# A change to a kernel

A Trainium2 kernel in Tile for eight cores. Each change is traced through the code before it is run; then its result is given, and at the end why.

## The inputs

From the reference program:

~~~python
kernel_name = 'mk_seq_postln_d2_jaxref_r4_4c2688'
~~~

The reference program's inputs, by name, type and shape, before any split over the cores:

~~~text
L0_attn_x: bfloat16 [2, 1024, 512]
L0_attn_Wk: bfloat16 [512, 512]
L0_attn_Wv: bfloat16 [512, 512]
L0_attn_Wr: bfloat16 [512, 512]
L0_attn_Wo: bfloat16 [512, 512]
L0_attn_time_decay: bfloat16 [16, 32]
L0_attn_time_first: bfloat16 [16, 32]
L0_ffn_SU_ug: bfloat16 [512]
L0_ffn_SU_dp: bfloat16 [2048]
L0_ffn_Wscale_ug: bfloat16 [4096]
L0_ffn_Wscale_dp: bfloat16 [512]
L0_ffn_W_up: bfloat16 [2048, 512]
L0_ffn_W_gate: bfloat16 [2048, 512]
L0_ffn_W_down: bfloat16 [512, 2048]
L1_attn_qkv_w: bfloat16 [1536, 512]
L1_attn_qkv_b: bfloat16 [1536]
L1_attn_out_w: bfloat16 [512, 512]
L1_attn_out_b: bfloat16 [512]
L1_ffn_router_w: bfloat16 [8, 512]
L1_ffn_shared_gate: bfloat16 [352, 512]
L1_ffn_shared_up: bfloat16 [352, 512]
L1_ffn_shared_down: bfloat16 [512, 352]
L1_ffn_w_gate: bfloat16 [8, 352, 512]
L1_ffn_w_up: bfloat16 [8, 352, 512]
L1_ffn_w_down: bfloat16 [8, 512, 352]
~~~

## The kernel

This version passes the check below. Parts that the changes do not touch are left out, as marked.

~~~python
import math
import ml_dtypes
import numpy as np
import concourse.bass as bass
from concourse import mybir
ALL = ("core_a", "core_b", "hbm")
GRP = [list(range(8))]
F32 = mybir.dt.float32
BF = mybir.dt.bfloat16
ACT = mybir.ActivationFunctionType
ALU = mybir.AluOpType
AX = mybir.AxisListType
BFNP = ml_dtypes.bfloat16
def input_shard_spec():
    quad = ("core_b", "hbm")
    return {
        "L0_attn_x": ("core_a", None, None),
        "L0_attn_Wk": (quad, None),
        "L0_attn_Wv": (quad, None),
        "L0_attn_Wr": (quad, None),
        "L0_attn_Wo": (ALL, None),
        "L0_attn_time_decay": (quad, None),
# ... lines 23 to 35 left out
REGION = {"early": 0, "moe": 0, "ffn": 78336, "late": 78336, "ext": 135680, "msg": 135680}
ORDERED = {mybir.EngineType.PE, mybir.EngineType.Activation, mybir.EngineType.DVE}
def _hadamard(n):
    h = np.ones((1, 1), np.float32)
    while h.shape[0] < n:
        h = np.block([[h, h], [h, -h]])
    return h
def _rope_table():
    freqs = np.arange(0, 32, 2, dtype=np.float32) / np.float32(32)
    ang = np.arange(1024, dtype=np.float32)[:, None] * freqs[None, :]
    emb = np.concatenate([np.sin(ang), np.cos(ang)], axis=-1).astype(np.float32)
    return np.ascontiguousarray(np.tile(emb.T, (4, 1)))
def kernel(tc, ins, outs):
    nc = tc.nc
    out = outs[0]
    pid = nc.partition_id()
    h128 = _hadamard(128)
    tri = (np.arange(128)[None, :] >= np.arange(128)[:, None]).astype(np.float32)
    c_const = nc.inline_tensor(
        np.concatenate([np.eye(128, dtype=np.float32), h128, -h128, tri], axis=1).astype(BFNP), name="c_const"
    )
    c_rope = nc.inline_tensor(_rope_table(), name="c_rope")
    sel = np.zeros((9, 8, 396), np.float32)
    for e in range(8):
        sel[e, e, :352] = 0.5
    sel[8, :, 352:] = 0.5
    c_sel = nc.inline_tensor(sel.reshape(9, 3168).astype(BFNP), name="c_sel")
    with (
        tc.sbuf_pool(name="sb", bufs=1) as sb,
        tc.sbuf_pool(name="ov", bufs=1) as ov_pool,
    ):
        def T(shape, dt=BF, name=None):
            return sb.tile(shape, dt, name=name)
        cursor = {}
        def O_(region, shape, dt=BF, name=None, at=None):
            size = int(np.prod(shape[1:])) * (4 if dt == F32 else 2)
            size = (size + 31) // 32 * 32
            base = REGION[region] + (cursor.get(region, 0) if at is None else at)
            if at is None:
                cursor[region] = cursor.get(region, 0) + size
            return ov_pool.tile(shape, dt, name=name, offset=base)
        chain = []
        def bcast(dst, src, pattern, form):
            with tc.collective(replica_groups=GRP, shared_outs=[dst], sems=1, stream=len(chain)) as cc:
                (recv,) = cc.sems
                inc = cc.remote_dma_broadcast_einops(dst, src, remote_sem=recv, **{form: pattern})
                cc.wait_inc(recv, inc, acquire=[dst])
                trig = cc.last_trigger
            if chain:
                tc.add_manual_dep(
                    trig.ins,
                    chain[-1].ins.name,
                    mybir.DependencyInfo(mybir.DependencyClass.NoSync, mybir.DependencyReason.DATA),
                    reason="exchange order",
                )
            chain.append(trig)
        ld = nc.sync.dma_start
        idle = T([128, 512], BF, "idle")
        nc.vector.memset(idle[:], 0.0)
        tdff = T([128, 4], F32, "tdff")
        nc.vector.memset(tdff[:], 0.0)
        nc.scalar.activation(tdff[:, 3:4], tdff[:, 3:4], ACT.Exp)
        consts = T([128, 512], BF, "consts")
        ld(out=consts[:], in_=c_const[:, :])
        ident = consts[:, 0:128]
        had = consts[:, 128:384].rearrange("p (a b) -> p a b", a=2)
        tri_t = consts[:, 384:512]
        wkvr = O_("early", [128, 3, 512], BF, "wkvr")
        ld(out=wkvr[:, 0, :], in_=ins["L0_attn_Wk"][:, :])
        x_at = cursor["early"]
        x = O_("early", [128, 8, 512], BF, "x")
        xv = ins["L0_attn_x"][0].rearrange("(n p) h -> p n h", p=128)
        for n in range(2):
            ld(out=x[:, 2 * n : 2 * n + 2, :], in_=xv[:, 2 * n : 2 * n + 2, :])
        tdf = T([128, 2], BF, "tdf")
        ld(out=tdf[:, 0:1], in_=ins["L0_attn_time_decay"].rearrange("h (s o) -> (h s) o", o=1))
        ld(out=tdf[:, 1:2], in_=ins["L0_attn_time_first"].rearrange("h (s o) -> (h s) o", o=1))
        ld(out=wkvr[:, 1, :], in_=ins["L0_attn_Wv"][:, :])
        ld(out=wkvr[:, 2, :], in_=ins["L0_attn_Wr"][:, :])
        for n in range(2, 4):
            ld(out=x[:, 2 * n : 2 * n + 2, :], in_=xv[:, 2 * n : 2 * n + 2, :])
        wo_r = O_("early", [64, 512], BF, "wo_r")
        ld(out=wo_r[:], in_=ins["L0_attn_Wo"][:, :])
        gu_r = O_("early", [128, 2, 2, 512], BF, "gu_r")
        for g, k in enumerate(("L0_ffn_W_gate", "L0_ffn_W_up")):
            ld(out=gu_r[:, g, :, :], in_=ins[k].rearrange("(a p) h -> p a h", p=128))
        wd_r = O_("early", [64, 2048], BF, "wd_r")
        ld(out=wd_r[:], in_=ins["L0_ffn_W_down"][:, :])
        moe_r = [O_("ffn", [88, 4, 512], BF, f"moe_r{g}", at=(48 + 4 * g) * 1024) for g in range(2)]
        moe_h = O_("ext", [44, 2, 512], BF, "moe_h")
        for g, (wk, sk) in enumerate((("L1_ffn_w_gate", "L1_ffn_shared_gate"), ("L1_ffn_w_up", "L1_ffn_shared_up"))):
            ld(out=moe_r[g][:], in_=ins[wk][0].rearrange("(a p) h -> p a h", p=88))
            ld(out=moe_h[:, g, :], in_=ins[sk][:, :])
        qkv_r = O_("ext", [64, 3, 512], BF, "qkv_r")
        ld(
            out=qkv_r[:],
            in_=ins["L1_attn_qkv_w"].rearrange("(a p) h -> p a h", p=512)[bass.ds(pid * 64, 64), :, :],
        )
        md_r = O_("ext", [64, 8, 396], BF, "md_r")
        ld(out=md_r[:, :, 0:352], in_=ins["L1_ffn_w_down"].rearrange("e h i -> h e i"))
        ld(out=md_r[:, :, 352:396], in_=ins["L1_ffn_shared_down"].rearrange("h (e i) -> h e i", e=8))
        vecs = T([52, 128], BF, "vecs")
        ld(out=vecs[48:52, :], in_=ins["L0_ffn_SU_ug"].rearrange("(n p) -> n p", p=128))
        ld(out=vecs[0:32, :], in_=ins["L0_ffn_Wscale_ug"].rearrange("(n p) -> n p", p=128))
        ld(out=vecs[32:48, :], in_=ins["L0_ffn_SU_dp"].rearrange("(n p) -> n p", p=128))
        wsdp = T([64, 1], BF, "wsdp")
        ld(out=wsdp[:], in_=ins["L0_ffn_Wscale_dp"].rearrange("(n o) -> n o", o=1))
        ow_r = O_("ext", [64, 512], BF, "ow_r")
        ld(out=ow_r[:], in_=ins["L1_attn_out_w"][:, :])
        rt_r = T([8, 512], BF, "rt_r")
        ld(out=rt_r[:], in_=ins["L1_ffn_router_w"][:, :])
        xres = O_("early", [128, 2, 512], BF, "xres")
        ld(
            out=xres[:], in_=ins["L0_attn_x"][0, bass.ds((pid % 4) * 256, 256), :].rearrange("(t p) h -> p t h", p=128)
        )
        rope = T([128, 256], F32, "rope")
        ld(out=rope[:], in_=c_rope[:, bass.ds((pid % 4) * 256, 256)])
        rows = T([128, 1024], BF, "rows")
        nc.gpsimd.memset(rows[:], 0.0)
        ld(out=rows[0:1, 0:512], in_=ins["L1_attn_qkv_b"][1024:1536].rearrange("(o n) -> o n", o=1))
        ld(out=rows[0:1, 512:1024], in_=ins["L1_attn_out_b"].rearrange("(o n) -> o n", o=1))
        brow = T([128, 128], BF, "brow")
        nc.gpsimd.memset(brow[:], 0.0)
        for a in range(2):
            ld(
                out=brow[0:8, a * 64 : a * 64 + 64],
                in_=ins["L1_attn_qkv_b"][a * 512 : a * 512 + 512].rearrange("(s d) -> s d", s=8),
            )
        ones = T([128, 128], BF, "ones")
        nc.gpsimd.memset(ones[:], 1.0)
        eps5 = T([128, 1], F32, "eps5")
        nc.gpsimd.memset(eps5[:], 1e-5)
        eps6 = T([128, 1], F32, "eps6")
        nc.gpsimd.memset(eps6[:], 1e-6)
        with tc.manual_schedule(engines=ORDERED), tc.psum_pool(name="psA", bufs=1) as psA:
            def bank(dt=F32, name="bk"):
                if dt == F32:
                    return psA.tile([128, 512], F32, name=name, tag="bk", bufs=8)
                return psA.tile([128, 1024], BF, name=name, tag="bk", bufs=8)
            def V_(out, in_):
                nc.vector.tensor_copy(out, in_)
            def A_(out, in_):
                nc.scalar.copy(out, in_)
            def keep_busy(dst, n):
                for _ in range(n):
                    nc.tensor.matmul(dst, idle[:, 0:128], idle[:], start=True, stop=True)
            keep_busy(bank(F32, "warm")[:], 7)
            wT = O_("early", [128, 3, 4, 128], BF, "wT")
            xT = O_("early", [128, 4, 1024], BF, "xT")
            rw = O_("early", [128, 2, 4, 256], BF, "rw")
            wt_s = O_("early", [128, 1024], F32, "wt_s")
            wv_s = O_("early", [128, 1024], F32, "wv_s")
            den = O_("early", [128, 1024], F32, "den")
            num = O_("early", [128, 1024], F32, "num")
            th = O_("early", [128, 1024], BF, "th")
            gu_s = O_("early", [128, 2, 2, 4, 128], BF, "gu_s")
            def prep_w(n, cp):
                pt = bank(BF, "ptw")
                for k in range(4):
                    nc.tensor.transpose(pt[:, k * 128 : (k + 1) * 128], wkvr[:, n, k * 128 : (k + 1) * 128], ident)
                cp(wT[:, n].rearrange("p k o -> p (k o)"), pt[:, 0:512])
            def prep_x(n0, cp):
                pt = bank(BF, "ptx")
                for j in range(2):
                    for k in range(4):
                        nc.tensor.transpose(
                            pt[:, (k * 2 + j) * 128 : (k * 2 + j + 1) * 128],
                            x[:, n0 + j, k * 128 : (k + 1) * 128],
                            ident,
                        )
                cp(xT[:, :, n0 * 128 : n0 * 128 + 256], pt[:].rearrange("p (k j) -> p k j", k=4))
            e10 = float(np.exp(np.float32(10.0)))
            em10 = float(np.exp(np.float32(-10.0)))
            rv = rw[:, 0].rearrange("p q f -> p (q f)")
            rv2 = rw[:, 1].rearrange("p q f -> p (q f)")
            def proj(half, n):
                sl = slice(half * 512, half * 512 + 512)
                pk = bank(F32, f"p{n}")
                for k in range(4):
                    nc.tensor.matmul(pk[:], wT[:, n, k, :], xT[:, k, sl], start=(k == 0), stop=(k == 3))
                if n == 0:
                    nc.scalar.activation(wt_s[:, sl], pk[:], ACT.Exp)
                if n == 2:
                    nc.scalar.activation(th[:, sl], pk[:], ACT.Tanh, scale=0.5)
                return pk
            def mixa(half, pv):
                sl = slice(half * 512, half * 512 + 512)
                nc.vector.tensor_tensor(wv_s[:, sl], wt_s[:, sl], pv[:], ALU.mult)
            def mixb_den(half):
                sl = slice(half * 512, half * 512 + 512)
                nc.vector.tensor_scalar(wt_s[:, sl], wt_s[:, sl], em10, e10, ALU.max, ALU.min)
                if half == 0:
                    nc.vector.tensor_scalar(wt_s[:, 0:1], wt_s[:, 0:1], tdff[:, 1:2], None, ALU.mult)
                dec = tdff[:, 0:1].to_broadcast([128, 512])
                i0 = 0.0 if half == 0 else den[:, 511:512]
                nc.vector.tensor_tensor_scan(den[:, sl], dec, wt_s[:, sl], i0, ALU.mult, ALU.add)
            def mixb_num(half):
                sl = slice(half * 512, half * 512 + 512)
                dec = tdff[:, 0:1].to_broadcast([128, 512])
                i1 = 0.0 if half == 0 else num[:, 511:512]
                nc.vector.tensor_tensor_scan(num[:, sl], dec, wv_s[:, sl], i1, ALU.mult, ALU.add)
            def inv(half):
                sl = slice(half * 512, half * 512 + 512)
                nc.scalar.activation(den[:, sl], den[:, sl], ACT.Ln, bias=eps6[:])
                nc.scalar.activation(den[:, sl], den[:, sl], ACT.Exp, scale=-1.0)
            def gated(half):
                sl = slice(half * 512, half * 512 + 512)
                nc.vector.tensor_tensor(wv_s[:, sl], num[:, sl], den[:, sl], ALU.mult)
                nc.vector.scalar_tensor_tensor(rv[:, sl], th[:, sl], 1.0, wv_s[:, sl], ALU.add, ALU.mult)
                (nc.gpsimd, nc.vector)[half].tensor_copy(rv2[:, sl], rv[:, sl])
            prep_w(0, V_)
            prep_x(0, V_)
            nc.scalar.activation(tdff[:, 2:3], tdf[:, 0:1], ACT.Exp)
            nc.scalar.activation(tdff[:, 0:1], tdff[:, 2:3], ACT.Exp, scale=-1.0)
            nc.scalar.activation(tdff[:, 1:2], tdf[:, 1:2], ACT.Exp)
            prep_x(2, A_)
            prep_w(1, V_)
            prep_w(2, V_)
            proj(0, 0)
            pv0 = proj(0, 1)
            mixb_den(0)
            prep_x(4, A_)
            prep_x(6, V_)
            proj(0, 2)
            mixa(0, pv0)
            mixb_num(0)
            h4 = _hadamard(4)
            def gu_t(kk, cp):
                pt = bank(BF, "ptgu")
                for k2 in range(2):
                    k = 2 * kk + k2
                    for g in range(2):
                        for hf in range(2):
                            c0 = (k2 * 4 + g * 2 + hf) * 128
                            nc.tensor.transpose(pt[:, c0 : c0 + 128], gu_r[:, g, hf, k * 128 : (k + 1) * 128], ident)
                for k2 in range(2):
                    cp(
                        gu_s[:, :, :, 2 * kk + k2, :].rearrange("p h g i -> p g h i"),
                        pt[:, k2 * 512 : k2 * 512 + 512].rearrange("p (g h i) -> p g h i", g=2, h=2),
                    )
            proj(1, 0)
            wo_s = O_("early", [128, 4, 64], BF, "wo_s")
            pt = bank(BF, "ptwo")
            for k in range(4):
                nc.tensor.transpose(pt[:, k * 64 : (k + 1) * 64], wo_r[:, k * 128 : (k + 1) * 128], ident[0:64, 0:64])
            nc.scalar.activation(wo_s[:].rearrange("p k o -> p (k o)"), pt[:, 0:256], ACT.Copy, scale=0.5)
            WO = O_("early", [128, 8, 256], BF, "WO")
            bcast(WO[:], wo_s[:].rearrange("p k o -> p (k o)"), "R p f -> S p R f", "repeat")
            proj(1, 2)
            nc.scalar.preload_act_table_set("natural_log_exp_and_others")
            pv1 = proj(1, 1)
            mixb_den(1)
            mixa(1, pv1)
            mixb_num(1)
            inv(0)
            inv(1)
            gu_t(0, A_)
            gu_t(1, A_)
            gated(0)
            gated(1)
            RWD = O_("early", [128, 8, 256], BF, "RWD")
            bcast(RWD[:], rw[:].rearrange("p a q f -> p (a q) f"), "R p S f -> S p R f", "rearrange")
            GU = [O_("ffn", [128, 8, 1024], BF, f"GU{hf}") for hf in range(2)]
            for hf in range(2):
                bcast(GU[hf][:], gu_s[:, hf].rearrange("p g k i -> p (g k i)"), "R p f -> S p R f", "repeat")
            wrm = bank(F32, "warm")
            keep_busy(wrm[:], 2)
            ptwd = bank(BF, "ptwd")
            for j in range(16):
                nc.tensor.transpose(ptwd[:, j * 64 : (j + 1) * 64], wd_r[:, j * 128 : (j + 1) * 128], ident[0:64, 0:64])
            ptq = bank(BF, "ptq")
            for k in range(4):
                for a in range(3):
                    c0 = k * 192 + a * 64
                    nc.tensor.transpose(ptq[:, c0 : c0 + 64], qkv_r[:, a, k * 128 : (k + 1) * 128], ident[0:64, 0:64])
                c0 = 768 + k * 64
                nc.tensor.transpose(ptq[:, c0 : c0 + 64], ow_r[:, k * 128 : (k + 1) * 128], ident[0:64, 0:64])
            ptv = bank(BF, "ptv")
            nc.tensor.transpose(ptv[:, 0:52], vecs[0:52, :], ident[0:52, 0:52])
            vT = T([128, 52], F32, "vT")
            su_ug = T([128, 4], F32, "su_ug")
            rtT = T([128, 4, 8], BF, "rtT")
            for k in range(4):
                nc.tensor.transpose(ptv[:, 64 + k * 8 : 72 + k * 8], rt_r[:, k * 128 : (k + 1) * 128], ident[0:8, 0:8])
            def moe_t(g, kk, pt):
                for k2 in range(2):
                    ks = slice((kk * 2 + k2) * 128, (kk * 2 + k2 + 1) * 128)
                    for a in range(4):
                        c0 = k2 * 400 + a * 88
                        nc.tensor.transpose(pt[:, c0 : c0 + 88], moe_r[g][:, a, ks], ident[0:88, 0:88])
                    c0 = k2 * 400 + 352
                    nc.tensor.transpose(pt[:, c0 : c0 + 44], moe_h[:, g, ks], ident[0:44, 0:44])
                return pt
            mg_s = [T([128, 4, 396], BF, f"mg_s{g}") for g in range(2)]
            def moe_c(g, kk, pt, cp):
                cp(
                    mg_s[g][:, 2 * kk : 2 * kk + 2, :],
                    pt[:, 0:800].rearrange("p (k i) -> p k i", k=2)[:, :, 0:396],
                )
            ptm = [moe_t(0, kk, bank(BF, "ptm")) for kk in range(2)]
            keep_busy(wrm[:], 7)
            A_(vT[:], ptv[:, 0:52])
            A_(su_ug[:], ptv[:, 48:52])
            A_(rtT[:].rearrange("p k e -> p (k e)"), ptv[:, 64:96])
            wdT = O_("early", [128, 1024], BF, "wdT")
            A_(wdT[:], ptwd[:])
            wsf = T([64, 1], F32, "wsf")
            nc.vector.tensor_scalar(wsf[:], wsdp[:], 1.0 / math.sqrt(2048.0), None, ALU.mult)
            diag = T([64, 64], F32, "diag")
            nc.vector.tensor_scalar(diag[:], ident[0:64, 0:64], wsf[:, 0:1], None, ALU.mult)
            onesf = T([64, 128], F32, "onesf")
            nc.gpsimd.memset(onesf[:], 1.0)
            qkv_s = T([128, 4, 192], BF, "qkv_s")
            ow_s = T([128, 4, 64], BF, "ow_s")
            A_(qkv_s[:].rearrange("p k i -> p (k i)"), ptq[:, 0:768])
            A_(ow_s[:].rearrange("p k o -> p (k o)"), ptq[:, 768:1024])
            moe_c(0, 0, ptm[0], A_)
            moe_c(0, 1, ptm[1], V_)
        with tc.manual_schedule(engines=ORDERED), tc.psum_pool(name="psB", bufs=1, reuse_waits="tile") as ps:
            def big(name="big"):
                return ps.tile([128, 2, 512], F32, name=name, tag="big", bufs=2)
            def sm(dt=F32, name="sm"):
                if dt == F32:
                    return ps.tile([128, 512], F32, name=name, tag="sm", bufs=2)
                return ps.tile([128, 1024], BF, name=name, tag="sm", bufs=2)
            def accum(t, name):
                return ps.tile([128, 512], F32, name=name, tag=f"acc{t}", bufs=1)
            def ln_stats(pre):
                st = sb.tile([128, 6], F32, name="lnst", tag="lnst", bufs=2)
                mv = sb.tile([128, 8], F32, name="lnmv", tag="lnmv", bufs=2)
                nc.vector.bn_stats(st[:], pre)
                nc.vector.bn_aggr(mv[:, 0:2], st[:])
                return mv
            def rstd_dve(mv):
                v, y0, a, y1 = mv[:, 4:5], mv[:, 5:6], mv[:, 6:7], mv[:, 7:8]
                nc.vector.tensor_scalar(v, mv[:, 1:2], 1e-5, 256.0, ALU.add, ALU.mult)
                nc.vector.tensor_scalar(
                    y0.bitcast(mybir.dt.int32), v.bitcast(mybir.dt.int32), -0.5, float(0x5F3759DF), ALU.mult, ALU.add
                )
                nc.vector.scalar_tensor_tensor(a, y0, v, y0, ALU.mult, ALU.mult)
                nc.vector.scalar_tensor_tensor(y1, a, 3.0, y0, ALU.subtract, ALU.mult)
                nc.vector.scalar_tensor_tensor(a, y1, v, y1, ALU.mult, ALU.mult)
                nc.vector.scalar_tensor_tensor(mv[:, 2:3], a, 12.0, y1, ALU.subtract, ALU.mult)
            def rstd_act(mv):
                nc.scalar.activation(mv[:, 4:5], mv[:, 1:2], ACT.Ln, bias=eps5[:])
                nc.scalar.activation(mv[:, 2:3], mv[:, 4:5], ACT.Exp, scale=-0.5)
            def ln_apply(mv, pre, dst_bf):
                nc.vector.tensor_scalar(dst_bf, pre, mv[:, 0:1], mv[:, 2:3], ALU.subtract, ALU.mult)
            def ln_f32(mv, pre, dst_f32):
                nc.vector.scalar_tensor_tensor(mv[:, 3:4], mv[:, 0:1], -1.0, mv[:, 2:3], ALU.mult, ALU.mult)
                nc.scalar.activation(dst_f32, pre, ACT.Identity, bias=mv[:, 3:4], scale=mv[:, 2:3])
            def xb_tile(name):
                return sb.tile([128, 512], BF, name=name, tag="xb", bufs=2)
            def transpose_tokens(src, name):
                dst = sb.tile([128, 4, 128], BF, name=name + "T", tag="xTt", bufs=4)
                pt = sm(BF, "pt" + name)
                for k in range(4):
                    nc.tensor.transpose(pt[:, k * 128 : (k + 1) * 128], src[:, k * 128 : (k + 1) * 128], ident)
                nc.vector.tensor_copy(dst[:].rearrange("p k j -> p (k j)"), pt[:, 0:512])
                return dst
            pre = [T([128, 512], F32, f"pre{t}") for t in range(2)]
            x1 = [T([128, 512], F32, f"x1_{t}") for t in range(2)]
            x2 = [T([128, 512], F32, f"x2_{t}") for t in range(2)]
            rbase = (pid // 4) * 4
            WOv = WO[:].rearrange("p r (k o) -> p k r o", k=4)
            def wo_mm():
                po = [sm(F32, "po") for t in range(2)]
                for t in range(2):
                    nc.tensor.matmul(po[t][:], ident, xres[:, t, :], start=True, stop=False)
                for t in range(2):
                    for k in range(4):
                        nc.tensor.matmul(
                            po[t][:],
                            RWD[:, bass.ds(rbase + k, 1), t * 128 : (t + 1) * 128].rearrange("p o f -> p (o f)"),
                            WOv[:, k],
                            start=False,
                            stop=(k == 3),
                        )
                return po
            x1T = [None, None]
            QKV = T([128, 4, 8, 192], BF, "QKV")
            OW = T([128, 8, 256], BF, "OW")
            order = [(hf, R) for hf in range(2) for R in range(8)]
            hT = [[None] * 4, [None] * 4]
            acc = [None, None]
            def ffn_up(t, j):
                if (t, j) == (1, 3):
                    pgu = [sm(F32, "pg")[:], sm(F32, "pu")[:]]
                else:
                    pgu = big("pgu")
                    pgu = [pgu[:, g, :] for g in range(2)]
                sil = [sb.tile([128, 128], BF, name="sil", tag="sil", bufs=12) for m in range(4)]
                hT[t][j] = O_("ffn", [128, 4, 128], BF, f"hT{t}{j}", at=48 * 1024 + (t * 4 + j) * 1024)
                for m in range(4):
                    hf, R = order[4 * j + m]
                    W = GU[hf][:, R].rearrange("p (g k i) -> p g k i", g=2, k=4)
# ... lines 432 to 440 left out
                for m in range(4):
                    hf, R = order[4 * j + m]
                    ia = 2 * R + hf
                    nc.scalar.activation(
                        sil[m][:], pgu[0][:, m * 128 : (m + 1) * 128], ACT.Silu, scale=vT[:, 16 + ia : 17 + ia]
                    )
                for m in range(4):
# ... lines 448 to 457 left out
            def ffn_down(t, j):
                if j == 0:
                    acc[t] = accum(t, f"acc{t}")
                for n in range(4 * j, 4 * j + 4):
                    hf, R = order[n]
                    nc.tensor.matmul(acc[t][:], hT[t][j][:, n % 4, :], WDv[:, 2 * R + hf], start=(n == 0), stop=(n == 15))
            def ffn_ln(t):
                nc.vector.tensor_tensor(pre[t][:], acc[t][:], x1[t][:], ALU.add)
                x2b = xb_tile("x2b")
                mv = ln_stats(pre[t][:])
                (rstd_dve, rstd_act)[t](mv)
                ln_apply(mv, pre[t][:], x2b[:])
                return x2b, mv
            qkv_ps = [None, None]
            def qkv_bias(t):
                pq, pvp = big("pq"), accum(t, "pvp")
                for half in range(2):
                    nc.tensor.matmul(
                        pq[:, half],
                        brow[:],
                        ident[:, half * 4 : half * 4 + 4].unsqueeze(2).to_broadcast([128, 4, 128]),
                        start=True,
                        stop=False,
                    )
                nc.tensor.matmul(pvp[:], ones[:], rows[:, 0:512], start=True, stop=False)
                qkv_ps[t] = (pq, pvp)
            def qkv(t, x2T):
# ... lines 485 to 487 left out
                for half in range(2):
                    for s4 in range(4):
                        S = half * 4 + s4
                        dst = pq[:, half, s4 * 128 : (s4 + 1) * 128]
                        for k in range(4):
                            nc.tensor.matmul(dst, QKV[:, k, S, 0:128], x2T[:, k, :], start=False, stop=(k == 3 and s4 == 3))
                    for s0, ns in ((0, 4),):
                        nc.vector.tensor_tensor(
                            qk_s[t][:, half * 4 + s0 : half * 4 + s0 + ns, 0:128],
                            pq[:, half, s0 * 128 : (s0 + ns) * 128].rearrange("p (s f) -> p s f", s=ns),
                            rope[:, t * 128 : (t + 1) * 128].unsqueeze(1).to_broadcast([128, ns, 128]),
                            ALU.mult,
                        )
                    if half == 0:
                        for k in range(4):
                            nc.tensor.matmul(pvp[:], x2T[:, k, :], QKV[:, k, :, 128:192], start=False, stop=(k == 3))
                nc.scalar.copy(v34[:, :, :, 0:32], pvp[:].rearrange("p (s h d) -> p s h d", s=8, h=2))
                bcast(QKM[t][:], qk_s[t][:], "R p S f -> S p R f", "rearrange")
            def had_t(src):
                signed = sb.tile([128, 4, 128], BF, name="x1sT", tag="xTt", bufs=4)
                pt = ps.tile([128, 1024], BF, name="ptx1", tag="acc0", bufs=1)
                for k in range(4):
                    nc.tensor.transpose(pt[:, k * 128 : (k + 1) * 128], src[:, k * 128 : (k + 1) * 128], ident)
                for k in range(4):
                    nc.vector.tensor_scalar(
                        signed[:, k, :], pt[:, k * 128 : (k + 1) * 128], su_ug[:, k : k + 1], None, ALU.mult
                    )
                return signed
            def had_mm(signed):
                ph = ps.tile([128, 512], F32, name="ph", tag="acc1", bufs=1)
# ... lines 518 to 523 left out
                dst = sb.tile([128, 4, 128], BF, name="x1T", tag="xTt", bufs=4)
                nc.scalar.activation(
                    dst[:].rearrange("p k j -> p (k j)"), ph[:], ACT.Copy, scale=1.0 / math.sqrt(512.0)
                )
                return dst
            wdv = wdT[:].rearrange("p (ah f) -> p ah f", ah=4)
            bt0 = O_("early", [128, 16, 64], F32, "bt0", at=x_at)
            bt1 = O_("early", [128, 16, 64], F32, "bt1", at=x_at + 4096)
            pdt = []
            def wd_mm(ap):
                if ap == 0:
                    pdt.append(big("pd"))
                for u in range(2):
                    for a2 in range(4):
                        s = 0 if h4[ap * 2 + u, a2] > 0 else 1
                        nc.tensor.matmul(
                            pdt[0][:, ap, u * 256 : (u + 1) * 256], had[:, s, :], wdv[:, a2, :], start=(a2 == 0), stop=(a2 == 3)
                        )
            def wd_scale(ap):
                nc.vector.tensor_tensor(
                    bt0[:, ap * 8 : ap * 8 + 8, :],
                    pdt[0][:, ap].rearrange("p (j o) -> p j o", o=64),
                    wsB[:].unsqueeze(1).to_broadcast([128, 8, 64]),
                    ALU.mult,
                )
            wd_s = O_("early", [128, 16, 64], BF, "wd_s")
            def wd_stage(s, cur, nxt):
                d = 1 << s
                cv = cur[:].rearrange("p (n two d) o -> p n two d o", two=2, d=d)
                nv = nxt[:].rearrange("p (n two d) o -> p n two d o", two=2, d=d)
                nc.vector.tensor_tensor(nv[:, :, 0], cv[:, :, 0], cv[:, :, 1], ALU.add)
                nc.vector.tensor_tensor(nv[:, :, 1], cv[:, :, 0], cv[:, :, 1], ALU.subtract)
            po0, po1 = wo_mm()
# ... lines 557 to 559 left out
            md_s = T([128, 25, 64], BF, "md_s")
            nc.gpsimd.memset(md_s[:, 24, :], 0.0)
            mdf = md_r[:].rearrange("p e i -> p (e i)")
            def md_prep():
                pt = big("ptmd")[:].bitcast(BF).rearrange("p a f -> p (a f)")
                for b in range(25):
                    w = min(128, 3168 - b * 128)
                    nc.tensor.transpose(pt[0:w, b * 64 : (b + 1) * 64], mdf[:, b * 128 : b * 128 + w], ident[0:64, 0:64])
                return pt
            def md_copy(pt):
                nc.scalar.copy(md_s[:, 0:24, :].rearrange("p b o -> p (b o)"), pt[:, 0:1536])
                nc.scalar.copy(md_s[0:96, 24, :], pt[0:96, 1536:1600])
# ... lines 572 to 577 left out
            rstd_act(mv1)
            A_(wsB[:], pb[:, 0:64])
            nc.scalar.preload_act_table_set("silu_and_others")
            wsu = T([128, 16], F32, "wsu")
            nc.vector.tensor_tensor(wsu[:], vT[:, 0:16], vT[:, 32:48], ALU.mult)
# ... lines 583 to 595 left out
            WD = O_("ffn", [128, 8, 1024], BF, "WD")
# ... lines 597 to 600 left out
            MG = [O_("moe", [128, 4, 8, 396], BF, f"MG{g}") for g in range(2)]
# ... lines 602 to 607 left out
            x1T[1] = had_mm(sg1)
            moe_c(1, 0, pt0, A_)
            ffn_down(0, 0)
            pt0 = moe_t(1, 1, sm(BF, "ptm")[:])
            moe_c(1, 1, pt0, A_)
            ffn_up(1, 0)
            for j in range(1, 4):
# ... lines 615 to 622 left out
            QKM = [O_("msg", [128, 8, 196], BF, f"QKM{t}") for t in range(2)]
            qk_s = [O_("msg", [128, 8, 196], BF, f"qk_s{t}") for t in range(2)]
            qkv_bias(0)
            qkv(0, x2T0)
            kT = [O_("late", [64, 8, 128], BF, f"kT{t}", at=t * 2048) for t in range(2)]
            def k_rows(t):
                for b in range(2):
                    nc.vector.tensor_copy(kT[t][:, b * 4 : b * 4 + 4, :], QKM[t][64:128, b * 4 : b * 4 + 4, 0:128])
# ... lines 631 to 634 left out
            BANKS = (
# ... lines 636 to 639 left out
            for t in range(2):
                for n, bk in enumerate(BANKS[t]):
# ... lines 642 to 646 left out
                    assert c == 512
            o_s = [O_("late", [128, 8, 2, 32], BF, f"o_s{t}", at=24 * 1024 + t * 1024) for t in range(2)]
            O = [O_("late", [128, 8, 64], BF, f"O{t}", at=26 * 1024 + t * 1024) for t in range(2)]
            def mask_tile(t, n, Pn):
                if t == 0 and n == 1:
                    diag = Pn[:].rearrange("p h (c f) -> p h c f", f=128)[:, :, 0:4:3, :]
                    nc.vector.tensor_tensor(
                        diag, diag, tri_t.unsqueeze(1).unsqueeze(1).to_broadcast([128, 2, 2, 128]), ALU.mult
                    )
                elif n < 3 + t:
                    diag = Pn[:, :, 0:128]
                    nc.vector.tensor_tensor(diag, diag, tri_t.unsqueeze(1).to_broadcast([128, 2, 128]), ALU.mult)
            def score_tile(t, b, n, P, mask=True):
# ... lines 660 to 662 left out
                for j, s0 in BANKS[t][n]:
                    w = (4 - s0) * 128
                    for h in range(2):
                        hp = slice(h * 32, h * 32 + 32)
                        nc.tensor.matmul(
                            pss[:, h, c : c + w],
# ... lines 669 to 674 left out
                    c += w
                Pn = O_("late", [128, 2, 512], BF, f"P{u}{n}", at=4096 + (u % 2) * 10240 + n * 2048)
                nc.scalar.activation(Pn[:], pss[:], ACT.Exp, scale=sc)
                P.append(Pn)
                if mask:
# ... lines 680 to 693 left out
            def normalise(t, b, pvt):
                pv = pvt[:, 0:272].rearrange("p (s h d) -> p s h d", s=4, h=2)
                rec = sb.tile([128, 4, 2], F32, name="rec", tag="rec", bufs=2)
                nc.vector.reciprocal(rec[:], pv[:, :, :, 32])
                in_lo = sb.tile([128, 8], F32, name="in_lo", tag="in_lo", bufs=2)
# ... lines 699 to 709 left out
            def count_rows(t):
                pct = sm(F32, "pct")
                nc.tensor.matmul(pct[0:1, 0:16], ones[:, 0:1], in_rng[t][:], start=True, stop=True)
                with nc.allow_low_precision("a count up to 2048 is exact"):
                    nc.vector.tensor_reduce(count[t][:], pct[0:1, 0:16], AX.X, ALU.add)
            def exact_attention(t):
                good = nc.values_load(
# ... lines 717 to 720 left out
                with tc.If(good < 2048):
                    L = 36 * 1024 + 512
                    neg = O_("late", [128, 2, 128], BF, f"neg{t}", at=L)
                    kA = O_("late", [64, 2, 4, 128], BF, f"kA{t}", at=L + 512)
                    qA = O_("late", [64, 512], BF, f"qA{t}", at=L + 2560)
                    Pj = O_("late", [128, 8, 512], BF, f"Pj{t}", at=L + 3584)
                    oA = O_("late", [33, 512], BF, f"oA{t}", at=L + 11776)
                    st = O_("late", [128, 8], F32, f"st{t}", at=L + 12800)
                    nm = O_("late", [128, 4], BF, f"nm{t}", at=L + 12832)
                    rc = O_("late", [128, 4], F32, f"rc{t}", at=L + 12864)
                    nc.vector.tensor_tensor(neg[:, 0, :], tri_t, ident, ALU.subtract)
                    nc.vector.tensor_scalar(neg[:, 0, :], neg[:, 0, :], -1e30, None, ALU.mult)
# ... lines 733 to 737 left out
                    for b in range(2):
                        for h in range(2):
                            hp = slice(h * 32, h * 32 + 32)
                            for s in range(4):
                                pss = [accum(par, "psq") for par in range(2)]
# ... lines 743 to 753 left out
                                dg = pss[t][:, s * 128 : s * 128 + 128]
                                nc.vector.tensor_tensor(dg, dg, neg[:, 0, :], ALU.add)
                                for par, w in ((0, (s + 1) * 128), (1, (s + t) * 128)):
                                    if w:
# ... lines 758 to 772 left out
                            for j, s0 in js:
# ... lines 774 to 777 left out
                                if j % 2 == t:
                                    dg = pss[:, s0 * 128 : s0 * 128 + 128]
                                    nc.vector.tensor_tensor(dg, dg, neg[:, 1, :], ALU.add)
                                nc.scalar.activation(Pj[:, j, s0 * 128 : 512], pss[:, s0 * 128 : 512], ACT.Exp, scale=sc)
                            pv = sm(F32, "pvk")
                            for j, s0 in js:
# ... lines 784 to 802 left out
            def o_exchange(t):
                bcast(O[t][:], o_s[t][:].rearrange("p s h d -> p s (h d)"), "R p S d -> S p R d", "rearrange")
# ... lines 805 to 807 left out
            def out_mm_a(t, oT):
                po2 = sm(F32, "po2")
                nc.tensor.matmul(po2[:], ones[:], rows[:, 512:1024], start=True, stop=False)
                for k in range(2):
                    nc.tensor.matmul(po2[:], oT[:, k, :], OWv[:, k], start=False, stop=False)
                return po2
            def out_mm_b(t, oT, po2):
                for k in range(2, 4):
                    nc.tensor.matmul(po2[:], oT[:, k, :], OWv[:, k], start=False, stop=(k == 3))
            def out_mm(t, oT):
                po2 = out_mm_a(t, oT)
                out_mm_b(t, oT, po2)
                return po2
            def out_ln(t, po2):
                nc.vector.tensor_tensor(pre[t][:], po2[:], x2[t][:], ALU.add)
                x3b = xb_tile("x3b")
                mv = ln_stats(pre[t][:])
                (rstd_act, rstd_dve)[t](mv)
                ln_apply(mv, pre[t][:], x3b[:])
                return x3b, mv
            sel_t = O_("late", [128, 3168], BF, "sel_t", at=30 * 1024)
            nc.gpsimd.memset(sel_t[:], 0.0)
            ld(out=sel_t[0:9, :], in_=c_sel[:, :])
            combT = [T([128, 128], BF, f"combT{t}") for t in range(2)]
            for t in range(2):
                nc.gpsimd.memset(combT[t][:], 1.0)
            def router_mm(t):
                plg = sm(F32, "plg")
                for k in range(4):
                    nc.tensor.matmul(plg[:, 0:8], x3T[t][:, k, :], rtT[:, k, :], start=(k == 0), stop=(k == 3))
                return plg
            def router(t, plg):
                lg = sb.tile([128, 8], F32, name="lg", tag="lg", bufs=2)
                m8 = sb.tile([128, 8], F32, name="m8", tag="m8", bufs=2)
                ex = sb.tile([128, 10], F32, name="ex", tag="ex", bufs=2)
                mk = sb.tile([128, 8], F32, name="mk", tag="mk", bufs=2)
                comb = sb.tile([128, 8], BF, name="comb", tag="comb", bufs=2)
                nc.vector.tensor_copy(lg[:], plg[:, 0:8])
                nc.vector.max(m8[:], lg[:])
                nc.vector.tensor_scalar(ex[:, 9:10], m8[:, 0:1], -1.0, None, ALU.mult)
                nc.scalar.activation(ex[:, 0:8], lg[:], ACT.Exp, bias=ex[:, 9:10], accum_out=ex[:, 8:9])
                nc.vector.reciprocal(ex[:, 8:9], ex[:, 8:9])
                nc.vector.scalar_tensor_tensor(mk[:], lg[:], m8[:, 1:2], ex[:, 0:8], ALU.is_ge, ALU.mult)
                nc.vector.tensor_scalar(comb[:], mk[:], ex[:, 8:9], None, ALU.mult)
                return comb
            def comb_rows(t, comb):
                pt = sm(BF, "ptc")
                nc.tensor.transpose(pt[0:8, 0:128], comb[:], ident)
                nc.vector.tensor_copy(combT[t][0:8, :], pt[0:8, 0:128])
            hE = [O_("late", [128, 26, 128], BF, f"hE{t}", at=4096 + t * 10240) for t in range(2)]
            MD = [O_("moe", [128, 8, n * 64], BF, f"MD{n}") for n in (12, 13)]
            MDv = [MD[i][:].rearrange("p r (b o) -> p b r o", o=64) for i in range(2)]
            G = [MG[g][:].rearrange("p k r i -> p k (r i)") for g in range(2)]
            accE = [None, None]
            def moe_mm(t, j, mid=None):
# ... lines 863 to 878 left out
                tg = sb.tile([128, 512], BF, name="tg", tag="tg", bufs=3)
                nc.scalar.activation(tg[0:w, 0:n], pgu[0:w, 0, 0:n], ACT.Tanh, scale=0.5)
                return bs, w, n, pgu, tg
            def moe_gate(t, j, state):
                bs, w, n, pgu, tg = state
                pc = sm(F32, "pc")
                for m, b in enumerate(bs):
                    nc.tensor.matmul(
                        pc[0:w, m * 128 : (m + 1) * 128], sel_t[:, b * 128 : b * 128 + w], combT[t][:], start=True, stop=True
                    )
                nc.vector.scalar_tensor_tensor(tg[0:w, 0:n], tg[0:w, 0:n], 1.0, pc[0:w, 0:n], ALU.add, ALU.mult)
                nc.vector.tensor_tensor(
                    hE[t][0:w, 4 * j : 4 * j + len(bs), :].rearrange("p b f -> p (b f)"),
# ... lines 892 to 895 left out
            def moe_up(t, j):
                moe_gate(t, j, moe_mm(t, j))
            def moe_down(t, j):
                if j == 0:
                    accE[t] = accum(t, f"accE{t}")
                for b in range(4 * j, min(4 * j + 4, 25)):
                    w = min(128, 3168 - b * 128)
                    nc.tensor.matmul(accE[t][:], hE[t][0:w, b, :], MDv[b // 12 if b < 24 else 1][0:w, b - 12 if b >= 12 else b], start=(b == 0), stop=(b == 24))
            ov = out.rearrange("b (r t p) h -> t p (b r) h", t=2, p=128)
            def finish_a(t):
                nc.vector.scalar_tensor_tensor(pre[t][:], x3[t][:], 2.0, accE[t][:], ALU.mult, ALU.add)
                return ln_stats(pre[t][:])
            def finish_b(t, mv):
                (rstd_dve, rstd_act)[t](mv)
                y = xb_tile("y")
                parts = 1 + t
                w = 512 // parts
                for c in range(parts):
                    cs = slice(c * w, c * w + w)
                    ln_apply(mv, pre[t][:, cs], y[:, cs])
                    Y = O_("late", [128, 8, w], BF, f"Y{t}{c}", at=(20 * 1024 + 768, c * 4096)[t])
                    bcast(Y[:], y[:, cs], "R p f -> S p R f", "repeat")
                    for r in range(0, 8, 4):
                        nc.sync.dma_start(out=ov[t][:, r : r + 4, cs], in_=Y[:, r : r + 4, :])
# ... lines 920 to 922 left out
            def S_(u, n, mask=True):
                score_tile(*units[u], n, Ps[u], mask)
            def M_(u, n):
                mask_tile(units[u][0], n, Ps[u][n])
            def V_rows(u, rows_, norm=True):
                for s in rows_:
                    if s == 0:
                        pvt[u] = accum(u % 2, "pvt")
                    value_rows(*units[u], Ps[u], pvt[u], s)
                if 3 in rows_ and norm:
                    normalise(*units[u], pvt[u])
            nc.scalar.preload_act_table_set("natural_log_exp_and_others")
            keep_busy(accum(0, "warm")[:], 3)
            ffn_down(1, 3)
# ... lines 937 to 983 left out
            V_rows(2, (2,))
            nc.vector.tensor_tensor(pre[0][:], po2[:], x2[0][:], ALU.add)
            x3b = xb_tile("x3b")
            mv0 = ln_stats(pre[0][:])
            rstd_dve(mv0)
            nc.scalar.preload_act_table_set("exp_and_others")
            V_rows(2, (3,))
            ln_apply(mv0, pre[0][:], x3b[:])
# ... lines 992 to 1029 left out
            for j in range(2, 7):
                moe_up(1, j)
                moe_down(1, j - 1)
            nc.scalar.preload_act_table_set("natural_log_exp_and_others")
            moe_down(1, 6)
            finish_b(1, finish_a(1))
~~~

## The check

Each version is built for the chip and then run in the instruction-level simulator with its race detector on. The run must end, and the outputs must be finite and agree with the reference within bounds. A version can fail by a data race, a semaphore race, a deadlock, NaN or inf, wrong values, a read of memory that it has not written, or a refusal by the build. The simulator fills memory that was never written with NaN and refuses most reads of bytes that still belong to an earlier tile. Tile gives a tile its slot at its first write; tiles of one tag take their slots in the order in which the code first writes them, while other ready work may be reordered; a deadlock over slots is found when the kernel is built. The race detector takes semaphore waits and drains, with what follows from them, as order. Queue order serves between TensorE's matmuls and transposes, except in the row-tile case below; on another engine it does not order a compute instruction's write after an earlier compute instruction's read, whatever the distance. It also counts as data races, when nothing orders them, two engines on one PSUM bank and 32-partition quadrant, reads included; two matmuls from different row tiles of one tiling mode into one bank and quadrant; and two Pool instructions in which different Q7 cores both read or both write the same 16 partitions, the cores being counted from each operand's start partition. A wait on an engine's compute instruction covers its earlier compute instructions. Most reads of SBUF or PSUM bytes last written under another tensor's name are refused, padding included.

## Change 1, to the kernel above

~~~diff
--- before.py
+++ after.py
@@ -167,6 +167,8 @@
         nc.gpsimd.memset(eps5[:], 1e-5)
         eps6 = T([128, 1], F32, "eps6")
         nc.gpsimd.memset(eps6[:], 1e-6)
+        one1 = T([128, 1], F32, "one1")
+        nc.gpsimd.memset(one1[:], 1.0)
         with tc.manual_schedule(engines=ORDERED), tc.psum_pool(name="psA", bufs=1) as psA:
             def bank(dt=F32, name="bk"):
                 if dt == F32:
@@ -187,7 +189,8 @@
             wv_s = O_("early", [128, 1024], F32, "wv_s")
             den = O_("early", [128, 1024], F32, "den")
             num = O_("early", [128, 1024], F32, "num")
-            th = O_("early", [128, 1024], BF, "th")
+            den_l = O_("ffn", [128, 1024], F32, "den_l", at=0)
+            th = O_("early", [128, 1024], F32, "th")
             gu_s = O_("early", [128, 2, 2, 4, 128], BF, "gu_s")
             def prep_w(n, cp):
                 pt = bank(BF, "ptw")
@@ -216,7 +219,7 @@
                 if n == 0:
                     nc.scalar.activation(wt_s[:, sl], pk[:], ACT.Exp)
                 if n == 2:
-                    nc.scalar.activation(th[:, sl], pk[:], ACT.Tanh, scale=0.5)
+                    nc.scalar.activation(th[:, sl], pk[:], ACT.Exp, scale=-1.0)
                 return pk
             def mixa(half, pv):
                 sl = slice(half * 512, half * 512 + 512)
@@ -234,15 +237,23 @@
                 dec = tdff[:, 0:1].to_broadcast([128, 512])
                 i1 = 0.0 if half == 0 else num[:, 511:512]
                 nc.vector.tensor_tensor_scan(num[:, sl], dec, wv_s[:, sl], i1, ALU.mult, ALU.add)
+            def ln_r(half):
+                sl = slice(half * 512, half * 512 + 512)
+                nc.scalar.activation(th[:, sl], th[:, sl], ACT.Ln, bias=one1[:])
+            def ln_den(half):
+                sl = slice(half * 512, half * 512 + 512)
+                nc.scalar.activation(den_l[:, sl], den[:, sl], ACT.Ln, bias=eps6[:])
+            def ln_sum(half, eng):
+                sl = slice(half * 512, half * 512 + 512)
+                eng.scalar_tensor_tensor(th[:, sl], th[:, sl], 88.0, den_l[:, sl], ALU.min, ALU.add)
             def inv(half):
                 sl = slice(half * 512, half * 512 + 512)
-                nc.scalar.activation(den[:, sl], den[:, sl], ACT.Ln, bias=eps6[:])
-                nc.scalar.activation(den[:, sl], den[:, sl], ACT.Exp, scale=-1.0)
+                nc.scalar.activation(th[:, sl], th[:, sl], ACT.Exp, scale=-1.0)
             def gated(half):
                 sl = slice(half * 512, half * 512 + 512)
-                nc.vector.tensor_tensor(wv_s[:, sl], num[:, sl], den[:, sl], ALU.mult)
-                nc.vector.scalar_tensor_tensor(rv[:, sl], th[:, sl], 1.0, wv_s[:, sl], ALU.add, ALU.mult)
+                nc.vector.tensor_tensor(rv[:, sl], num[:, sl], th[:, sl], ALU.mult)
                 (nc.gpsimd, nc.vector)[half].tensor_copy(rv2[:, sl], rv[:, sl])
+            nc.scalar.preload_act_table_set("natural_log_exp_and_others")
             prep_w(0, V_)
             prep_x(0, V_)
             nc.scalar.activation(tdff[:, 2:3], tdf[:, 0:1], ACT.Exp)
@@ -253,10 +264,11 @@
             prep_w(2, V_)
             proj(0, 0)
             pv0 = proj(0, 1)
+            prep_x(4, V_)
+            prep_x(6, A_)
             mixb_den(0)
-            prep_x(4, A_)
-            prep_x(6, V_)
             proj(0, 2)
+            ln_r(0)
             mixa(0, pv0)
             mixb_num(0)
             h4 = _hadamard(4)
@@ -274,25 +286,29 @@
                         pt[:, k2 * 512 : k2 * 512 + 512].rearrange("p (g h i) -> p g h i", g=2, h=2),
                     )
             proj(1, 0)
+            ln_den(0)
+            ln_sum(0, nc.gpsimd)
             wo_s = O_("early", [128, 4, 64], BF, "wo_s")
             pt = bank(BF, "ptwo")
             for k in range(4):
                 nc.tensor.transpose(pt[:, k * 64 : (k + 1) * 64], wo_r[:, k * 128 : (k + 1) * 128], ident[0:64, 0:64])
-            nc.scalar.activation(wo_s[:].rearrange("p k o -> p (k o)"), pt[:, 0:256], ACT.Copy, scale=0.5)
+            A_(wo_s[:].rearrange("p k o -> p (k o)"), pt[:, 0:256])
             WO = O_("early", [128, 8, 256], BF, "WO")
             bcast(WO[:], wo_s[:].rearrange("p k o -> p (k o)"), "R p f -> S p R f", "repeat")
             proj(1, 2)
-            nc.scalar.preload_act_table_set("natural_log_exp_and_others")
+            ln_r(1)
+            inv(0)
             pv1 = proj(1, 1)
             mixb_den(1)
+            ln_den(1)
             mixa(1, pv1)
+            ln_sum(1, nc.vector)
+            gated(0)
             mixb_num(1)
-            inv(0)
             inv(1)
+            gated(1)
             gu_t(0, A_)
             gu_t(1, A_)
-            gated(0)
-            gated(1)
             RWD = O_("early", [128, 8, 256], BF, "RWD")
             bcast(RWD[:], rw[:].rearrange("p a q f -> p (a q) f"), "R p S f -> S p R f", "rearrange")
             GU = [O_("ffn", [128, 8, 1024], BF, f"GU{hf}") for hf in range(2)]
~~~

### Trace

1. Hunks in order.
 - New `one1`, [128,1] F32 in pool `sb`, memset by Pool.
 - New `den_l`, [128,1024] F32 in region "ffn" at 0. `th` goes from BF to F32.
 - `proj` n==2: `Tanh, scale=0.5` becomes `Exp, scale=-1.0` into `th`.
 - New `ln_r`, `ln_den`, `ln_sum`. `inv` shrinks to one Exp over `th`; `gated` shrinks to one multiply and the copy. A table preload moves to the front.
 - `prep_x(4, V_)` and `prep_x(6, A_)` swap copy engines and move ahead of `mixb_den(0)`; `ln_r(0)` is added.
 - `ln_den(0)`, `ln_sum(0, nc.gpsimd)` are added; the `wo_s` scale of 0.5 goes; `inv`, `gated`, `gu_t` are reordered.

2. Does "early" still fit below 78336? Printed sums: wkvr 3072, x 8192 (11264), wo_r 1024 (12288), gu_r 4096 (16384), wd_r 4096 (20480), xres 2048 (22528), wT 3072 (25600), xT 8192 (33792), rw 4096 (37888), wt_s, wv_s, den, num 16384 (54272), th now 4096 (58368), gu_s 4096 (62464), wo_s 512 (62976), WO 4096 (67072), RWD 4096 (71168), wdT 2048 (73216), wd_s 2048 (75264). `bt0` and `bt1` use `at=x_at`=3072 and cover 3072 to 11264, exactly x. The printed tiles leave 3072 bytes. Later omitted lines could allocate more, which cannot be settled. `one1` adds one small padded tile in `sb`.

3. What does `den_l` overlap? It occupies 78336 to 82432. `at=0` leaves the cursor alone, so `GU0` still starts at 78336 and overlaps it. `moe_r0` starts at 78336+49152, clear of it. `GU0` is written remotely, so the question is whether a peer may write before this core's `ln_sum` has read `den_l`. `bcast` declares `shared_outs=[dst]`, so the destination is a tracked tile; `GU` is created after the last `ln_sum(1, nc.vector)`, and its slot needs the release of `den_l`, which depends on all its accessors. MG over "early" uses the same declared-output path. The readers of `den_l` wait for nothing that comes from GU, so the release cannot be circular.

4. Is the arithmetic the same? Old: (tanh(p/2)+1) * num / (den+eps) = 2 * sigmoid(p) * num/(den+eps), then Wo halved. New: th = exp(-p); `ln_r` gives ln(1+exp(-p)); `ln_sum` adds ln(den+1e-6); `inv` gives exp(-sum) = sigmoid(p)/(den+eps). `gated` multiplies by num, and Wo is now copied unscaled. The factors of two cancel exactly. F32 `th` matters because the sum goes through exp; it is F32.

5. Can a non-finite value arise? exp(-p) overflows only for p below about -88, and `min 88.0` comes only after Ln. Input scales are not printed; such a projection of the normal inputs is unlikely. `den` is a sum of positive terms: `wt_s` is clamped to at least exp(-10), the first column times a positive exponential, plus 1e-6 in the Ln. The log stays finite. exp(-99) at worst is tiny, not NaN.

6. Who writes before each read? `proj(0,2)` writes `th[:,0:512]`, `ln_r(0)` rewrites it, `ln_den(0)` writes `den_l[:,0:512]` after the scan in `mixb_den(0)`, then `ln_sum(0)` reads both. Half 1 writes columns 512 to 1023 likewise. `i0 = den[:, 511:512]` for half 1 reads the raw scan; `den` is no longer overwritten by `inv`, so that is right. The bias `one1` is written by Pool at the start. In-place use has identical element positions.

7. Is `ln_sum(0, nc.gpsimd)` legal? Its operands `th` and `den_l` are both SBUF, F32, start partition 0; the immediate is 88.0. The Trainium skill's GPSIMD page denies PSUM only and says elementwise work is slower there; it does not list this exact instruction, so a small doubt stays. Core k handles its own 16 partitions. Its consumer `inv(0)` is on ACT, ordered by a generated semaphore. The later Pool copy of `rv` to `rv2` has other bytes. `ln_sum(1)` on VectorE has two SBUF inputs both at partition 0, so the quadrant clause is not met.

8. PSUM slots of tag "bk", 8: warm, ptw(0), ptx(0), ptx(2), ptw(1), ptw(2), pk00, pv0 fill them. Tile 9, ptx(4), takes warm's slot, which no reader holds. Tile 10, ptx(6), takes ptw(0)'s, copied by VectorE. Tile 11, pk02, takes ptx(0)'s. pk10 takes ptx(2)'s, ptwo takes ptw(1)'s, pk12 takes ptw(2)'s, pv1 takes pk00's after the Exp. `mixa(0)` frees pv0's; gu_t(0), gu_t(1) and the next warm take slots freed earlier. Every release lies earlier in the written order.

9. Do the ordered queues form a cycle? ACT: Exp of pk02, `ln_r(0)`, Exp of pk10, `ln_den(0)` (needs VectorE `mixb_den(0)`), `wo_s`, Exp of pk12, `ln_r(1)`, `inv(0)` (needs Pool `ln_sum(0)`), `ln_den(1)` (needs `mixb_den(1)`), `inv(1)`, gu copies. VectorE: `mixb_den(0)`, `mixa(0)`, `mixb_num(0)`, `mixb_den(1)`, `mixa(1)`, `ln_sum(1)` (needs `ln_den(1)`), `gated(0)` (needs `inv(0)`), `mixb_num(1)`, `gated(1)`. Each wait points backwards. The gu copies stand after `inv(1)`, as before the change; for their slots PE's gu transposes wait on readers that are all earlier.

10. Tables: Exp, Ln and Copy only, after the front preload. The ScalarE page of the Trainium skill gives exp and ln one set, with copy in every set. Tanh is gone from this phase, so removing the later preload leaves no function missing.

11. Forecast: no certain fault. The riskiest access is `GU0` landing on `den_l`; `shared_outs=[dst]` with the tile release closes it. Remaining doubts are the Pool instruction's form and unseen "early" tiles. A pass is expected.

Verdict before the run: it passes the check (chance of passing: 82 in 100).

### Result

The version was refused by the build.

~~~text
ValueError: I-290: Engine Pool is invalid for TensorScalarPtr instruction. Must be DVE. A scalar_tensor_tensor runs only on the Vector engine (DVE), and the compiler refuses the program. Use nc.vector.scalar_tensor_tensor
~~~

## Trying a fix

The message refuses a TensorScalarPtr instruction on engine Pool and says that `scalar_tensor_tensor` runs only on DVE. The added helper `ln_sum(half, eng)` issues `eng.scalar_tensor_tensor(...)`, and the added call `ln_sum(0, nc.gpsimd)` makes Pool its engine. Step 7 left only a small doubt here; operands in SBUF at partition 0 do not make the form legal. The other call, `ln_sum(1, nc.vector)`, is legal, and the Pool branch in `gated` is a plain `tensor_copy`, which the passing version already had. No other printed line puts this instruction on Pool. The repair here issues half 0's minimum with 88.0 and its addition of `den_l` from VectorE. Changing the engine at the call does this and keeps the arithmetic, the fused form and the position.

~~~diff
--- before.py
+++ after.py
@@ -288,5 +288,5 @@
             proj(1, 0)
             ln_den(0)
-            ln_sum(0, nc.gpsimd)
+            ln_sum(0, nc.vector)
             wo_s = O_("early", [128, 4, 64], BF, "wo_s")
             pt = bank(BF, "ptwo")
~~~

The refused form leaves Pool, and half 1 already uses it on VectorE. The new entry stands between `mixb_num(0)` and `mixb_den(1)` and waits for `ln_den(0)` on ScalarE, which needs only the earlier `mixb_den(0)` and projections, so no cycle forms. No tile or bank is added. The refusal may have hidden a fault in the exp and ln values, in `GU0` over `den_l`, or in space taken by left-out "early" tiles; these risks look moderate. Chance of passing: 84 in 100.

The patched version passed the check.

The run confirms that moving half 0's sum to VectorE cures the refusal, and that the rest of the change passes the check; the patched version was not run on a chip. It gives up that sum's place on Pool beside VectorE's work. No other printed place needs mending. The forecast's "needs only" is too narrow: `ln_den(0)` also reads `bias=eps6[:]`, which an earlier Pool memset writes.

## Why change 1 failed

The rule comes from the message alone: the Vector engine is the one engine for a `scalar_tensor_tensor`, whatever its operands hold. Before the change every printed `scalar_tensor_tensor` stood on `nc.vector`: `gated` issued its fused add and multiply there, and Pool received a plain `tensor_copy`. The new `eng` parameter removed that protection for half 0.

On a chip. The build refuses this version, so no program exists and nothing reaches a chip.

The trace in hindsight. Step 7 failed. It asked whether `ln_sum(0, nc.gpsimd)` is legal, checked memory, dtype and partitions, and passed the open question of the instruction itself to step 11 as a remaining doubt beside a pass. Legal operands were taken to go most of the way towards a legal opcode on that engine.

The printed code gave a warning. Every other `scalar_tensor_tensor` printed in it is issued on `nc.vector`, while the Pool calls printed are `memset` and `tensor_copy`. This was the only fused two-operation form sent to Pool. That pattern is a hint; the rule itself is stated by the message.

In step 5 the `min 88.0` comes only after Ln. The patched version keeps that order and passes, so nothing in the drawn inputs made it fail the check. Its "exp(-99) at worst" is not a bound: the scan sums up to 1024 terms of up to exp(10), so with a decay near 1 the log of `den` can exceed 11. The result is then smaller still, but not NaN.

To carry over. When a change passes an engine as a parameter or moves an operation to `nc.gpsimd`, check the instruction itself against that engine, not only its operands. A `scalar_tensor_tensor` must stay on `nc.vector`.
